# A change to a kernel

A Trainium2 kernel in raw Bass. Each change is traced through the code before it is run; then its result is given, and at the end why.

## The inputs

From the reference program:

~~~python
kernel_name = 'mk_gnn_preln_d4_gnn_r32_be0a08'
~~~

The reference program's inputs, by name, type and shape:

~~~text
x: float32 [3125, 128]
src: int32 [103125]
dst: int32 [103125]
edge_attr_64: float32 [103125, 64]
edge_type_16: int32 [103125]
edge_weight1: float32 [103125, 1]
node_type_8: int32 [3125]
node_vec1: float32 [3125, 1]
L0_gnn_msg_W1: float32 [256, 128]
L0_gnn_msg_b1: float32 [128]
L0_gnn_msg_W2: float32 [128, 128]
L0_gnn_msg_b2: float32 [128]
L0_gnn_upd_W1: float32 [256, 128]
L0_gnn_upd_b1: float32 [128]
L0_gnn_upd_W2: float32 [128, 128]
L0_gnn_upd_b2: float32 [128]
L0_gnn_att_W1: float32 [256, 128]
L0_gnn_att_b1: float32 [128]
L0_gnn_att_W2: float32 [128, 1]
L0_gnn_att_b2: float32 [1]
L0_gnn_glb_W: float32 [128, 128]
L0_gnn_glb_b: float32 [128]
L1_gnn_eps: float32 []
L1_gnn_W1: float32 [128, 128]
L1_gnn_b1: float32 [128]
L1_gnn_gamma: float32 [128]
L1_gnn_beta: float32 [128]
L1_gnn_W2: float32 [128, 128]
L1_gnn_b2: float32 [128]
L2_gnn_type_emb: float32 [8, 128]
L2_gnn_Wk: float32 [256, 128]
L2_gnn_Wq: float32 [256, 128]
L2_gnn_Wv: float32 [256, 128]
L2_gnn_rel_scale: float32 [16, 8]
L2_gnn_Wo: float32 [128, 128]
L2_gnn_bo: float32 [128]
L2_gnn_Wskip: float32 [256, 128]
L2_gnn_gamma: float32 [128]
L2_gnn_beta: float32 [128]
L3_gnn_Wq: float32 [128, 128]
L3_gnn_bq: float32 [128]
L3_gnn_Wk: float32 [128, 128]
L3_gnn_bk: float32 [128]
L3_gnn_Wv: float32 [128, 128]
L3_gnn_bv: float32 [128]
L3_gnn_We: float32 [64, 8]
L3_gnn_be: float32 [8]
L3_gnn_Wc1: float32 [1, 32]
L3_gnn_bc1: float32 [32]
L3_gnn_Wc2: float32 [32, 8]
L3_gnn_bc2: float32 [8]
L3_gnn_Wd1: float32 [1, 16]
L3_gnn_bd1: float32 [16]
L3_gnn_Wd2: float32 [16, 8]
L3_gnn_bd2: float32 [8]
L3_gnn_Wo: float32 [128, 128]
L3_gnn_bo: float32 [128]
L3_gnn_gamma: float32 [128]
L3_gnn_beta: float32 [128]
~~~

## The kernel

This version passes the check below. Parts that the changes do not touch are left out, as marked.

~~~python
import numpy as np
import concourse.bass as bass
from concourse import mybir
from contextlib import ExitStack
f32 = mybir.dt.float32
i32 = mybir.dt.int32
bf16 = mybir.dt.bfloat16
ALU = mybir.AluOpType
ACT = mybir.ActivationFunctionType
AX = mybir.AxisListType
P = 128
N = 3125
E = 103125
F = 128
NB = -(-N // P)
NP = NB * P
H = 8
# ... lines 18 to 20 left out
NV = -(-((E + NB * (P - 1)) // P) // 16) * 16
ROWS = NV * P
PADHI = 30
ds = bass.ds
# ... lines 25 to 35 left out
    def sb(self, name, shape, dt=f32):
        return self.ctx.enter_context(self.nc.sbuf_tensor(name, shape, dt))
    def sem(self, name):
        self.sems.append(self.nc.alloc_semaphore(name=name))
        return self.sems[-1]
# ... lines 41 to 53 left out
    k["ident"] = top.sb("ident", [P, P])
    k["tri"] = top.sb("tri", [P, P])
    k["before"] = top.sb("before", [P, P])
# ... lines 57 to 136 left out
                nc.tensor.transpose(ps[:, t, 0:P], rows[:, t, :], k["ident"][:, :])
                nc.tensor.transpose(ps[:, t, P:2 * P], lo_f[:, t, :], k["ident"][:, :])
                nc.tensor.transpose(ps[:, t, 2 * P:3 * P], rows_s[:, t, :], k["ident"][:, :]).then_inc(turned, 1)
# ... lines 140 to 144 left out
class EdgeTerms:
# ... lines 146 to 166 left out
        self.hots, self.hidden = c.sem("type_hots"), c.sem("dist_hidden")
# ... lines 168 to 195 left out
    def load(self, sp, i, j, whole=True):
        G, b = self.G, j % 2
        at = (i * (4 * G) + j * G) * P
        sp.wait_ge(self.turned, i * 4 + (j + 1))
        if whole:
            sp.dma_start(self.raw[:, b, :, :], self.a["edge_attr_64"][ds(at, G * P), :].rearrange("(c p) f -> p c f", p=P)).then_inc(self.attr_in[b], 16)
        else:
            sp.dma_start(self.raw[:, b, 0, :], self.a["edge_attr_64"][at:at + P, :]).then_inc(self.attr_in[b], 16)
            sp.dma_start(self.raw[0:TAIL, b, 1, :], self.a["edge_attr_64"][at + P:at + P + TAIL, :]).then_inc(self.attr_in[b], 16)
# ... lines 205 to 207 left out
        for row, arrived, first, used in ((self.drow, self.dist_in[h], self.HID0, self.hidden), (self.trow, self.type_in[h], self.TYPE0, self.hots)):
# ... lines 209 to 216 left out
        for row, arrived, tail, first, used in ((self.drow, self.dist_in[0], self.dist_in[2], self.HID0, self.hidden),
                                                (self.trow, self.type_in[0], self.type_in[2], self.TYPE0, self.hots)):
# ... lines 219 to 246 left out
    def turn(self, pe, i, j, whole=True):
        b = j % 2
        pe.wait_ge(self.attr_in[b], i * 32 + (j // 2 * 16 + 16 + (0 if whole else 16)))
        pe.wait_ge(self.moved, i * 4 + (j + 1))
        for pair in range(2 if whole else 1):
            last = self.nc.tensor.transpose(self.ps[:, 6 + b, pair * P:(pair + 1) * P],
                                            self.raw[:, b, 2 * pair:2 * pair + 2, :].rearrange("p c f -> p (c f)"), self.k["ident"][:, :])
        last.then_inc(self.turned, 1)
# ... lines 255 to 268 left out
    def fill(self, act, i, j, whole=True):
        b, near, n = j % 2, slice(self.HID0, self.TYPE0), 2 * P if whole else P
        act.wait_ge(*self.rows_here(self.dist_in, i, j, whole))
        act.wait_ge(self.done, i * 4 + (j + 1))
        self.nc.scalar.activation(self.stack[near, b, :], self.drow[near, j, :], ACT.Relu, bias=self.bd1[near, 0:1],
                                  scale=self.wd1[near, 0:1]).then_inc(self.hidden, 1)
# ... lines 275 to 280 left out
def sort_edges(nc, k, key_col, lo_col, keys, rec, chunk_block, ps, scratch, tag, a, ends, loads, first):
# ... lines 282 to 285 left out
    with ExitStack() as ctx:
# ... lines 287 to 295 left out
        with ExitStack() as ctx2:
# ... lines 297 to 310 left out
            hots = s.sem("hots" + tag)
# ... lines 312 to 379 left out
        with ExitStack() as ctx2:
            s = Core(nc, ctx2)
            tot = s.sb("tot" + tag, [P, NB], i32)
            chunks = s.sb("chunks" + tag, [P, NB])
            upto = s.sb("upto" + tag, [P, NB])
            first = s.sb("first" + tag, [P, NB])
# ... lines 386 to 433 left out
                nc.tensor.matmul(ps[:, 7, 0:NB], k["ident"][0:LOWS, :], pair[:, 0, :], start=True, stop=False)
# ... lines 435 to 439 left out
                nc.tensor.transpose(ps[0:NB, 3, 0:P], first[:, :], k["ident"][:, :]).then_inc(step, 1)
# ... lines 441 to 445 left out
        with ExitStack() as ctx2:
# ... lines 447 to 455 left out
            found = s.sb("found" + tag, [P, 2, G, NB + 2])
# ... lines 457 to 462 left out
            hots, counted, copied, added = s.sem("one_hots" + tag), s.sem("counted" + tag), s.sem("run_copied" + tag), s.sem("counts_added" + tag)
# ... lines 464 to 472 left out
            CH = SLOTS * G
            @block.sync
            def _(sp):
                def load(i, j, n):
                    b = j % 2
                    sp.wait_ge(used, i * 4 + (j + 1))
                    at = (i * CH + j * G) * P
                    sp.dma_start(krow[:, b, 0:n, :], key_row[ds(at, n * P)].rearrange("(o n) -> o n", o=1).to_broadcast([P, n * P]).rearrange("q (c p) -> q c p", p=P)).then_inc(rows_in[b], 16)
                    sp.dma_start(lrow[:, b, 0:n, :], lo_row[ds(at, n * P)].rearrange("(o n) -> o n", o=1).to_broadcast([P, n * P]).rearrange("q (c p) -> q c p", p=P)).then_inc(rows_in[b], 16)
# ... lines 482 to 493 left out
            def _(dve):
# ... lines 495 to 497 left out
                def ahead(i, j, n):
# ... lines 499 to 507 left out
                        last = nc.vector.scalar_tensor_tensor(junk[:, b, g, :], krow[:, b, g, :], key_col[:, ds(at + g, 1)], k["before"][:, :],
                                                              ALU.is_equal, ALU.mult, accum_out=found[:, b, g, NB:NB + 1])
# ... lines 510 to 542 left out
                nc.tensor.matmul(ps[:, 0, 0:G * NB], k["ident"][:, :], start4[:, :], start=True, stop=True, skip_group_check=True)
# ... lines 544 to 547 left out
                def step(i, j, n, after):
                    b = j % 2
                    pe.wait_ge(hots, i * 8 + (2 * j + 1))
                    for g in range(n - 1):
                        done = count(b, g, g + 1, n - 1)
                    done.then_inc(counted, 1)
                    if after is not None:
                        terms.turn(pe, *after)
                    terms.multiply(pe, i, j, kept, n == G)
                    pe.wait_ge(copied, i * 4 + (j + 1))
                    pe.wait_ge(hots, i * 8 + (2 * j + 2))
                    pe.wait_ge(chosen, i * 4 + (j + 1))
                    for g in range(n):
                        done = nc.tensor.matmul(ps[:, 2 + b, g * NB:(g + 1) * NB], hot_lo_t[:, b, g, :], run[:, b, g, :],
                                                start=True, stop=True, skip_group_check=True)
                    done.then_inc(looked, 1)
                    if n == G:
                        for g in range(n):
                            done = count(b, g, 0, g)
                        done.then_inc(added, 1)
# ... lines 568 to 577 left out
                def step(i, j, n, after, again):
                    b = j % 2
                    act.wait_ge(counted, i * 4 + (j + 1))
                    nc.scalar.activation(run[:, b, 0:n, :].rearrange("p g t -> p (g t)"), ps[:, 0, 0:n * NB], ACT.Copy).then_inc(copied, 1)
                    if after is not None:
                        terms.fill(act, *after)
                    if again:
                        for g in range(n):
                            act.wait_ge(sent[j][g], i * 16)
                    nc.scalar.activation(out[:, j, 0:n, 0:2], keys[:, ds(i * CH + j * G, n), :], ACT.Copy).then_inc(named, 1)
                    act.wait_ge(terms.done, i * 4 + (j + 3))
                    nc.scalar.activation(out[:, j, 0:n, 2:W_REC], ps[:, 4 + b, 0:n * 3 * H].rearrange("p (g w) -> p g w", g=n), ACT.Copy).then_inc(kept, 1)
# ... lines 590 to 600 left out
                def step(i, j, n):
                    pool.wait_ge(placed, i * 4 + (j + 1))
                    pool.wait_ge(named, i * 4 + (j + 1))
                    pool.wait_ge(kept, i * 4 + (j + 3))
                    pool.sem_inc(admitted, 1)
                    for g in range(n):
                        nc.gpsimd.indirect_dma_start(rec, bass.IndirectOffsetOnAxis(pos[:, j, g:g + 1], 0),
                                                     out[:, j, g, :], None).then_inc(sent[j][g], 16)
# ... lines 609 to 631 left out
        first = c.sb("first_of", [P, NT])
# ... lines 633 to 732 left out
    first, jobs = [], []
# ... lines 734 to 794 left out
        self.a, self.x_in, self.first, self.jobs, self.rec, self.sums = a, x_in, first, jobs, rec, sums
# ... lines 796 to 844 left out
def wide(ps):
    return ps[:, :, :].rearrange("p b n -> p (b n)")
# ... lines 847 to 851 left out
        self.rows, self.table, self.ps, self.loads = rows, table, ps, loads
# ... lines 853 to 861 left out
        nc, k, ps, SP = self.nc, self.k, self.ps, len(SPANS)
# ... lines 863 to 869 left out
                last = nc.tensor.transpose(ps[:, 1 + n % 2, q * P:(q + 1) * P], self.loads.nodes[:, a // P + q, :], k["ident"][:, :])
# ... lines 871 to 897 left out
        nc, k, ps, SP = self.nc, self.k, self.ps, len(SPANS)
# ... lines 899 to 948 left out
def layernorm(nc, k, xt, out, ps, tag, relu=True, fetch=None):
# ... lines 950 to 1007 left out
def node_rows(nc, k, parts, width, bias, dest, ps, tag, dram=None, later=None):
# ... lines 1009 to 1039 left out
U = 8
ITERS = NV // (2 * U)
WORK = 7
# ... lines 1043 to 1050 left out
def attention_messages(nc, k, w, g, table, ht, ps, tag):
    with ExitStack() as ctx:
# ... lines 1053 to 1068 left out
        hots = c.sem("hots" + tag)
        spread = c.sem("spread" + tag)
        summed, cut, dotted = c.sem("summed" + tag), c.sem("cut" + tag), c.sem("dotted" + tag)
        gated, weighted, added = c.sem("gated" + tag), c.sem("weighted" + tag), c.sem("added" + tag)
        block = ctx.enter_context(nc.Block())
        CH = RING * U
# ... lines 1075 to 1103 left out
        def _(dve):
# ... lines 1105 to 1122 left out
            def weigh(i, j, m):
                if m == 0:
                    dve.wait_ge(gated, i * RING + (j + 3))
                    dve.wait_ge(added, i * CH + (j * U + U))
                for q in (2 * m, 2 * m + 1):
                    nc.vector.tensor_scalar(hot_s[:, j % 2, q, :], k["iota"][:, :], g["loc"][:, ds(i * CH + (j * U + q), 1)],
                                            att[:, j % 2, q:q + 1], ALU.is_equal, ALU.mult).then_inc(weighted, 1)
# ... lines 1130 to 1143 left out
            def step(i, j, n):
                return (i + (j + n) // RING, (j + n) % RING)
# ... lines 1146 to 1168 left out
        def _(pe):
# ... lines 1170 to 1192 left out
            def half_step(now, before):
                if now is not None:
                    blocks = load_blocks(nc, g["block"], now[0] * CH + now[1] * U, U, NB - 1)
# ... lines 1196 to 1211 left out
def collect(nc, k, ps, acc_t, sums, n_sums, tag, scale=None):
# ... lines 1213 to 1233 left out
                last = nc.tensor.transpose(wide(ps)[:, t * P:(t + 1) * P], rows[:, t * P:(t + 1) * P], k["ident"][:, :])
# ... lines 1235 to 1250 left out
class PlaceChunks:
# ... lines 1252 to 1254 left out
        self.near = c.sb("chunk_locs", [P, TILES1, P], bf16)
# ... lines 1256 to 1262 left out
        self.ahead = c.sb("chunks_ahead", [P, 2, TILES1])
# ... lines 1264 to 1268 left out
        self.step, self.placed, self.blocked = c.sem("place_steps"), c.sem("chunks_placed"), c.sem("chunks_blocked")
# ... lines 1270 to 1276 left out
    def load(self, sp):
        full = TILES1 - 1
        sp.wait_ge(self.blanked, 2)
        for row, to in ((self.g["src_row"], self.rows[:, :, 0:P]), (self.g["loc_row"], self.near[:, :, :])):
            sp.dma_start(to[:, 0:full, :], row[0:full * P * P].rearrange("(t v p) -> v t p", v=P, p=P)).then_inc(self.loaded, 16)
            sp.dma_start(to[0:NV - full * P, full, :], row[full * P * P:NV * P].rearrange("(v p) -> v p", p=P)).then_inc(self.loaded, 16)
# ... lines 1283 to 1287 left out
        first, count = g["chunk_first"], g["chunk_count"]
# ... lines 1289 to 1324 left out
class ReadChunks:
# ... lines 1326 to 1332 left out
        self.ps = ps
        self.loaded, self.lined, self.stored = c.sem("slots_loaded"), c.sem("slots_lined"), c.sem("slots_stored")
        self.turned, self.kept = c.sem("slots_turned"), c.sem("slots_kept")
    def load(self, sp):
        sp.dma_start(self.rows[:, :, :], self.order.table.rearrange("(t v) w -> v t w", v=P)).then_inc(self.loaded, 16)
        sp.dma_start(self.line[:, :].rearrange("o (v z) -> o v z", z=1), self.order.table[:, 2 * P:2 * P + 1].rearrange("v (o z) -> o v z", o=1), allow_slow_non_contiguous=True).then_inc(self.lined, 16)
        sp.wait_ge(self.loaded, 16)
        sp.dma_start(self.order.src_row.rearrange("(t v) p -> v t p", v=P), self.rows[:, :, 0:P]).then_inc(self.stored, 16)
        sp.wait_ge(self.stored, 16)
    def part(self, n):
        first = n % 2 * 4
        return n // 2, first, min(4, TILES1 - first)
    def turn(self, pe, n):
        which, first, count = self.part(n)
        pe.wait_ge(self.loaded, 16)
        if n:
            pe.wait_ge(self.kept, n)
        for t in range(count):
            last = self.nc.tensor.transpose(self.ps[:, 7, t * P:(t + 1) * P], self.rows[:, first + t, which * P:(which + 1) * P], self.k["ident"][:, :])
        last.then_inc(self.turned, 1)
    def keep(self, dve, n):
        which, first, count = self.part(n)
# ... lines 1355 to 1425 left out
                last = nc.tensor.matmul(wide(ps)[:, at], bias[:, t, :], k["ident"][:, :], start=False, stop=True)
# ... lines 1427 to 1448 left out
def add_into(nc, xt, terms, tag):
    with ExitStack() as ctx:
        c = Core(nc, ctx)
        added = c.sem("x_added" + tag)
# ... lines 1453 to 1462 left out
        for step in range(STEPS0):
# ... lines 1464 to 1482 left out
def neighbour_adds(nc, k, order, rows, sums, dense, ps, tag):
    with ExitStack() as ctx:
# ... lines 1485 to 1505 left out
        turned, spread, joined = c.sem("dst_hots" + tag), c.sem("src_hots" + tag), c.sem("joined" + tag)
        moved, multiplied, added = c.sem("tally_moved" + tag), c.sem("multiplied" + tag), c.sem("added" + tag)
# ... lines 1508 to 1517 left out
        def _(sp):
            def load(i, h):
                sp.dma_start(srow[:, h, :], order.src_row[ds(half(i, h, SPARSE) + DENSE, SPARSE), :].rearrange("(o c) p -> o (c p)", o=1)
                             .to_broadcast([P, SPARSE * P])).then_inc(rows_in[h], 16)
# ... lines 1522 to 1566 left out
            def step(i, h, first):
                opening = first and h == 0
                if h == 0:
                    locate(i, 0, first)
                    locate(i, 1, first)
                target(i, h, first)
                match(i, h, 0)
                line(i, h, (0, 1), first)
                match(i, h, 1)
                line(i, h, (2, 3), first)
                if h == 0:
                    locate(i, 2, first)
                shift(i, h)
                line(i, h, (4, 5), first)
                place(i, h, first)
                line(i, h, (6, 7), first)
                if h == 0:
                    locate(i, 3, first)
                for t in range(4):
                    if not opening:
                        add(i, h, t)
                    line(i, h, (2 * t + 8, 2 * t + 9), first)
# ... lines 1589 to 1622 left out
            def step(i, h, first):
                opening = first and h == 0
                if not opening:
                    take_tally(i, h, first and h == 1)
                    if h == 1:
                        own_rows(i)
                keep(i, h, 0, opening)
                keep(i, h, 1, opening)
                take(i, h, 0, first)
                take(i, h, 1, first)
# ... lines 1633 to 1673 left out
                nc.tensor.matmul(ps[:, 7, 0:F], k["ident"][:, :], flat[:, ds(blocks_at(i * GROUP, 1)[0] * F, F)],
                                 start=True, stop=True, skip_group_check=True).then_inc(fetched, 1)
# ... lines 1676 to 1684 left out
            def step(i, h, first):
                opening = first and h == 0
                if h == 1:
                    fetch(i, first)
                mine = blocks_at(half(i, h, SPARSE) + DENSE, 8)
                count(i, h, 0, opening)
                count(i, h, 1, opening)
                for v in range(GROUP):
                    visit(i, h, v, opening)
                    if v % 2 == 1 and v < 8 and not opening:
                        multiply(i, h, v // 2, first)
                    if v == 3:
                        total(i, h, 0, mine[0:4], opening)
                    if v == 9:
                        total(i, h, 1, mine[4:8], False)
# ... lines 1700 to 1713 left out
            def step(i, h, first):
                pool.wait_ge(placed, half(i, h, 1) + 1)
                for q in range(QUADS):
                    pool.wait_ge(made, quad(i, h, q + 1))
                    for t in range(TABLES):
                        if not (first and h == 0 and q == 0):
                            pool.wait_ge(sent[t], i * (32 * QUADS) + 16 * (h * QUADS + q))
                        pool.sem_inc(admitted, 1)
                        nc.gpsimd.indirect_dma_start(sums[t], bass.IndirectOffsetOnAxis(idx[:, h, 4 * q + t:4 * q + t + 1], 0),
                                                     out[:, h, 4 * q + t, :], None, compute_op=ALU.add).then_inc(sent[t], 16)
# ... lines 1724 to 1730 left out
def gin_nodes(nc, k, w, sums, ht, dense, acc_t, xt, ps):
    LEFT = N - SPANS[-1][0]
    with ExitStack() as ctx:
# ... lines 1734 to 1742 left out
        scale = c.sb("gin_scale", [P, 1])
# ... lines 1744 to 1746 left out
        made, kept, step, rooted = c.sem("gin_made"), c.sem("gin_kept"), c.sem("gin_steps"), c.sem("gin_rooted")
# ... lines 1748 to 1802 left out
        def _(act):
# ... lines 1804 to 1806 left out
            nc.scalar.activation(root[:, :], var[:, :], ACT.Sqrt, bias=k["eps"][:, 0:1], scale=1.0 / N).then_inc(rooted, 1)
            act.wait_ge(step, 7)
            for a, b in SPANS:
                nc.scalar.activation(sq[:, a:b], cen[:, a:b], ACT.Relu, bias=offset[:, 0:1], scale=scale[:, 0:1]).then_inc(cut, 1)
        @block.tensor
        def _(pe):
            def turn(s):
                a, b = SPANS[s]
                pe.wait_ge(joined, s + 1)
                for t in range(a // P, b // P):
                    last = nc.tensor.transpose(ps[:, s, t * P - a:(t + 1) * P - a], part[:, 0, t, :], k["ident"][:, :])
                last.then_inc(turned, 1)
# ... lines 1819 to 1838 left out
def edge_products(nc, k, g, table, wide_row, here, width, got, spool, ps, tag, terms=None):
    with ExitStack() as ctx:
# ... lines 1841 to 1847 left out
        indexed, admitted, hots, spread = c.sem("indexed" + tag), c.sem("adm" + tag), c.sem("hots" + tag), c.sem("spread" + tag)
        multiplied, summed = c.sem("multiplied" + tag), c.sem("headed" + tag)
# ... lines 1850 to 1854 left out
        CH = 2 * U
        PR = U // 2
        @block.sync
        def _(sp):
            with sp.Fori(0, ITERS) as i:
                for j in range(2):
                    sp.wait_ge(hots, i * 2 + (j + 1))
# ... lines 1862 to 1879 left out
        def _(pool):
            def gather(i, j, again):
# ... lines 1882 to 1884 left out
                for q in range(U):
                    if q % 2 == 0:
                        pool.wait_ge(multiplied, i * (2 * PR) + (j * PR + q // 2 + 1))
# ... lines 1888 to 1896 left out
        def _(dve):
            dve.sem_inc(hots, 2)
            dve.sem_inc(multiplied, 2 * PR)
            for j in range(2):
                nc.vector.tensor_copy(idx[:, j, :], g["src"][:, j * U:(j + 1) * U]).then_inc(indexed, 1)
            def one_hots(i, j):
                dve.wait_ge(rows_in[j], i * 16 + 16)
                dve.wait_ge(spread, i * (2 * PR) + (j * PR + PR))
                nc.vector.tensor_scalar(hot_t[:, j, :], rows[:, j, :], k["part"][:, 0:1], None, ALU.is_equal).then_inc(hots, 1)
            def combine(i, j):
                at = i * CH + j * U
                def heads(m):
                    dve.wait_ge(multiplied, i * (2 * PR) + (2 * PR + j * PR + m + 1))
                    nc.vector.tensor_reduce(got[:, ds(at + 2 * m, 2), 0, :], prod[:, j, 2 * m:2 * m + 2, :].rearrange("p q (h d) -> p q h d", h=H),
                                            AX.X, ALU.add).then_inc(summed, 1)
                for m in range(PR):
                    for q in (2 * m, 2 * m + 1):
                        dve.wait_ge(gathered[j][q], i * 16 + 16)
                    dve.wait_ge(spread, i * (2 * PR) + (2 * PR + j * PR + m + 1))
                    bank = ps[:, WORK, 0:2 * width].rearrange("p (q f) -> p q f", q=2)
                    if extra:
                        nc.vector.tensor_copy(got[:, ds(at + 2 * m, 2), 1, :], bank[:, :, F:width])
                    nc.vector.tensor_tensor(prod[:, j, 2 * m:2 * m + 2, :], there[:, j, 2 * m:2 * m + 2, 0:F], bank[:, :, 0:F],
                                            ALU.mult).then_inc(multiplied, 1)
# ... lines 1921 to 1925 left out
            with dve.Fori(0, ITERS - 1) as i:
# ... lines 1927 to 1934 left out
        def _(pe):
            pe.sem_inc(spread, 2 * PR)
            def target_rows(i, j):
                blocks = load_blocks(nc, g["block"], i * CH + j * U, U, NB - 1)
                pe.wait_ge(hots, i * 2 + (j + 3))
                for m in range(PR):
                    pe.wait_ge(multiplied, i * (2 * PR) + (2 * PR + j * PR + m))
                    for q in (2 * m, 2 * m + 1):
                        last = nc.tensor.matmul(ps[:, WORK, (q % 2) * width:(q % 2 + 1) * width], hot_t[:, j, q * P:(q + 1) * P],
                                                here[:, :, :].rearrange("p t f -> p (t f)")[:, ds(blocks[q] * width, width)],
                                                start=True, stop=True, skip_group_check=True)
                    last.then_inc(spread, 1)
            with pe.Fori(0, ITERS) as i:
# ... lines 1948 to 1952 left out
def hgt_pass(nc, k, g, table, query, rec, low, ps):
    tag = "2"
    GROUPS = RING * LOOPS
    with ExitStack() as ctx:
        c = Core(nc, ctx)
        here = c.sb("here" + tag, [P, NB, F])
        idx = c.sb("idx" + tag, [P, RING, U], i32)
        there = c.sb("there" + tag, [P, RING, U, 2 * F])
# ... lines 1961 to 1966 stand in the diff
        rel = c.sb("rel" + tag, [P, 2, U, H])
        ex = c.sb("ex" + tag, [P, 2, U, H])
        empty = c.sb("empty", [P, NV])
        most = c.sb("group_most" + tag, [P, 2])
        found = c.sb("found_most" + tag, [P, 2])
        shift = c.sb("shift" + tag, [P, 2])
        fade = c.sb("fade" + tag, [P, 2])
# ... lines 1974 to 1977 left out
        admitted, landed, hots, spread = c.sem("adm" + tag), c.sem("landed" + tag), c.sem("hots" + tag), c.sem("spread" + tag)
        multiplied, summed = c.sem("multiplied" + tag), c.sem("headed" + tag)
# ... lines 1980 to 1986 stand in the diff
        rel_in = [c.sem(f"rel_in{j}" + tag) for j in range(2)]
        block = ctx.enter_context(nc.Block())
        CH = RING * U
        HALF = U // 2
        records = rec.rearrange("(p v) w -> p v w", p=P)[:, :, 2 + 2 * H:2 + 3 * H]
        @block.sync
        def _(sp):
            for j in range(RING):
                sp.dma_start(idx[:, j, :], g["src"][:, j * U:(j + 1) * U]).then_inc(indexed[j], 16)
            with sp.Fori(0, LOOPS) as i:
                for j in range(RING):
                    sp.wait_ge(hots, i * RING + (j + 1))
# ... lines 1999 to 2006 left out
            for j in range(2):
                sp.wait_ge(rel_in[j], 16 * LOOPS * RING // 2)
            for j in range(RING):
                sp.wait_ge(indexed[j], 16 * (LOOPS + 1))
        @block.gpsimd
        def _(pool):
            with pool.Fori(0, LOOPS) as i:
# ... lines 2014 to 2021 left out
        def _(dve):
            dve.sem_inc(hots, 2)
            dve.sem_inc(scaled, 2)
            dve.sem_inc(placed, RING * PIECES)
            nc.vector.memset(shift[:, :], FAR).then_inc(prepared, 1)
            nc.vector.memset(low[:, :], FAR).then_inc(prepared, 1)
            nc.vector.tensor_scalar(empty[:, :], g["loc"][:, :], 0.0, -FAR, ALU.is_lt, ALU.mult).then_inc(prepared, 1)
            nc.vector.tensor_copy(begun[:, :], g["block"][:, :].rearrange("o (n u) -> o n u", u=U)[:, :, 0]).then_inc(prepared, 1)
# ... lines 2030 to 2033 left out
            nc.vector.tensor_copy(begun_all[:, :], ps[:, WORK, 0:GROUPS]).then_inc(prepared, 1)
            dve.wait_ge(prepared, 5)
            nc.vector.tensor_tensor(passed[:, :, :], k["iota"][:, None, 0:NB].to_broadcast([P, GROUPS, NB]),
                                    begun_all[:, :].rearrange("p (n o) -> p n o", o=1).to_broadcast([P, GROUPS, NB]), ALU.is_lt).then_inc(prepared, 1)
            dve.wait_ge(prepared, 6)
            nc.vector.tensor_scalar(passed[:, :, :], passed[:, :, :], 2 * FAR, FAR, ALU.mult, ALU.subtract).then_inc(prepared, 1)
            dve.wait_ge(prepared, 7)
            def targets(i, j):
                dve.wait_ge(rows_in[j % 2], i * (RING // 2 * 16) + (j // 2 * 16 + 16))
                for at in range(0, U * P, PIECE * P):
                    last = nc.vector.tensor_scalar(hot_t[:, j % 2, at:at + PIECE * P], rows[:, j % 2, at:at + PIECE * P], k["part"][:, 0:1], None, ALU.is_equal)
                last.then_inc(hots, 1)
# ... lines 2046 to 2054 stand in the diff
                dve.wait_ge(multiplied, i * (2 * RING) + (2 * j + 2))
                if not first:
                    dve.wait_ge(weighed, i * RING + (j - 1))
                nc.vector.tensor_reduce(dots[:, b, :, :], prod[:, b, :, :].rearrange("p q (h d) -> p q h d", h=H), AX.X, ALU.add).then_inc(summed, 1)
# ... lines 2059 to 2065 left out
                nc.vector.tensor_reduce(most[:, b:b + 1], dots[:, b, :, :], AX.XY, ALU.max).then_inc(topped, 1)
            def places(i, j, first):
                if not first:
                    dve.wait_ge(added, i * RING + (j - 1))
                for q in range(0, U, PIECE):
                    nc.vector.tensor_tensor(hot_s[:, j % 2, q:q + PIECE, :], k["iota"][:, None, :].to_broadcast([P, PIECE, P]),
                                            g["loc"][:, ds(i * CH + (j * U + q), PIECE)].rearrange("p (c o) -> p c o", o=1).to_broadcast([P, PIECE, P]), ALU.is_equal)
            def running(i, j, first):
                b = j % 2
                dve.wait_ge(turned, i * RING + (j + 1))
                nc.vector.tensor_reduce(found[:, b:b + 1], ps[:, WORK, 0:P], AX.X, ALU.max).then_inc(reduced, 1)
                dve.wait_ge(reduced, i * RING + (j + 1))
                if not first:
                    dve.wait_ge(faded, i * RING + j)
                nc.vector.scalar_tensor_tensor(shift[:, b:b + 1], found[:, b:b + 1], -1.0, shift[:, 1 - b:2 - b], ALU.mult, ALU.min).then_inc(shifted, 1)
                dve.wait_ge(shifted, i * RING + (j + 1))
                nc.vector.scalar_tensor_tensor(low[:, :], passed[:, ds(i * RING + j, 1), :].rearrange("p o t -> p (o t)"), shift[:, b:b + 1], low[:, :],
# ... lines 2083 to 2090 left out
            def group(now, before, ahead, early):
                if now is not None:
                    product(*now, 0)
                if before is not None:
                    places(*before, early)
                    running(*before, early)
                    values(*before)
                if now is not None:
                    product(*now, 1)
                    logits(*now, early)
                if ahead is not None:
                    targets(*ahead)
            def after(i, j, n):
                return (i + (j + n) // RING, (j + n) % RING)
            targets(0, 0)
            targets(0, 1)
            for j in range(RING):
                group((0, j), (0, j - 1) if j else None, after(0, j, 2), j <= 2)
            with dve.Fori(1, LOOPS - 1) as i:
                for j in range(RING):
                    group((i, j), after(i, j, -1), after(i, j, 2), False)
            for j in range(RING):
                group((LOOPS - 1, j), after(LOOPS - 1, j, -1), after(LOOPS - 1, j, 2) if j + 2 < RING else None, False)
# ... lines 2114 to 2121 stand in the diff
                act.wait_ge(shifted, i * RING + (j + 1))
                if n is None or n >= 2:
# ... lines 2124 to 2142 stand in the diff
                if t >= 7:
                    pe.wait_ge(row_kept, t - 6)
                for n, (xt, wt) in enumerate(query):
# ... lines 2146 to 2148 left out
            zero_accumulators(nc, k, ps)
            pe.wait_ge(prepared, 4)
            nc.tensor.matmul(ps[:, WORK, 0:GROUPS], k["ones"][0:1, :], begun[:, :], start=True, stop=True).then_inc(starts, 1)
# ... lines 2152 to 2165 stand in the diff
                if chunks[0] == 0:
                    pe.wait_ge(rescaled, i * RING + (j + 1))
                for q in chunks:
                    if q % PIECE == 0:
                        pe.wait_ge(placed, i * (RING * PIECES) + ((j + RING) * PIECES + q // PIECE + 1))
                    nc.tensor.matmul(wide(ps)[:, ds(blocks[q] * F, F)], hot_s[:, j % 2, q, :], msg[:, j % 2, q, :],
                                     start=False, stop=True, skip_group_check=True)
                    last = nc.tensor.matmul(wide(ps)[:, ds(blocks[q] * H + NP, H)], hot_s[:, j % 2, q, :], ex[:, j % 2, q, :],
                                            start=False, stop=True, skip_group_check=True)
                if chunks[-1] == U - 1:
# ... lines 2176 to 2210 stand in the diff
        last_low = c.sb("last_low", [P, 1])
        block = ctx.enter_context(nc.Block())
        @block.vector
        def _(dve):
            nc.vector.tensor_reduce(last_low[:, :], low[:, :], AX.X, ALU.min).then_inc(lowest, 1)
        @block.scalar
        def _(act):
            act.wait_ge(lowest, 1)
            nc.scalar.activation(low[:, :], low[:, :], ACT.Exp, bias=last_low[:, 0:1], scale=-1.0)
def project(nc, k, parts, bias, add, out, ps, tag):
    with ExitStack() as ctx:
# ... lines 2222 to 2225 left out
        def _(pe):
            for a, b in SPANS:
                for n, (wt, xt) in enumerate(parts):
                    last = nc.tensor.matmul(wide(ps)[:, a:b], wt, xt[:, a:b], start=n == 0, stop=n == len(parts) - 1)
            last.then_inc(made, 1)
        @block.vector
        def _(dve):
            dve.wait_ge(made, 1)
            if add is None:
                nc.vector.tensor_scalar(out[:, :], wide(ps)[:, 0:NP], bias, None, ALU.add)
            else:
                nc.vector.scalar_tensor_tensor(out[:, :], wide(ps)[:, 0:NP], bias, add[:, :], ALU.add, ALU.add)
# ... lines 2238 to 2240 left out
        step, done = c.sem("elu_steps"), c.sem("elu_exp")
# ... lines 2242 to 2255 left out
def close_layer2(nc, k, w, low, ht, tet, xt, ids, ids_in, gid, ps):
    with ExitStack() as ctx:
# ... lines 2258 to 2272 left out
        step, w_turned, w_kept, w_made, w_ready = c.sem("share_steps"), c.sem("cw_turned"), c.sem("cw_kept"), c.sem("cw_made"), c.sem("cw_ready")
# ... lines 2274 to 2284 left out
        def _(dve):
            factor = low[:, :].rearrange("p (t o) -> p t o", o=1).to_broadcast([P, NB, H])
            per_head = sums[:, :].rearrange("p (t h) -> p t h", h=H)
            nc.vector.tensor_copy(sums[:, :], wide(ps)[:, NP:NP + NB * H]).then_inc(step, 1)
# ... lines 2289 to 2324 left out
                last = nc.tensor.transpose(ps[:, 7, n * F:(n + 1) * F], weight[:, :], k["ident"][:, :])
# ... lines 2326 to 2335 left out
                        last = nc.tensor.transpose(ps[:, n, q * P:(q + 1) * P], rows[:, n % 2, q * P:(q + 1) * P], k["ident"][:, :])
# ... lines 2337 to 2353 left out
        def _(act):
            nc.scalar.preload_act_table_set("natural_log_exp_and_others")
            act.wait_ge(w_turned, 1)
            nc.scalar.activation(w_t[:, :], ps[:, 7, 0:3 * F], ACT.Copy).then_inc(w_kept, 1)
            act.wait_ge(w_made, 1)
            nc.scalar.activation(w_c[:, :], ps[:, 7, 0:3 * F], ACT.Copy).then_inc(w_ready, 1)
            nc.scalar.activation(bo_c[:, :], ps[:, 7, 3 * F:3 * F + 1], ACT.Copy).then_inc(w_ready, 1)
# ... lines 2361 to 2390 left out
def norm_rows(nc, k, xt, ht, groups, ps, tag, fetch=None):
# ... lines 2392 to 2402 left out
        first = [sum(4 * width for _, width, _, _, _ in groups[:n]) for n in range(GR)]
# ... lines 2404 to 2501 left out
RING = 4
LOOPS = NV // (RING * U)
# ... lines 2504 to 2507 left out
def edge_scores(nc, k, g, table, rec, ids, ids_in, here, run, most, total, spool, ps):
    WIDTH = F + H
    with ExitStack() as ctx:
# ... lines 2511 to 2523 left out
        fade = c.sb("fade", [P, 2, P])
# ... lines 2525 to 2538 left out
        hots, spread, multiplied, reduced = c.sem("hots3"), c.sem("spread3p"), c.sem("multiplied3"), c.sem("headed3")
        added, scaled, scored, flipped = c.sem("term_added3"), c.sem("cons_scaled3"), c.sem("scored3"), c.sem("flipped3")
# ... lines 2541 to 2544 left out
        lowered, gapped, faded, lifted = c.sem("whole_lowered"), c.sem("gap_made"), c.sem("fade_made"), c.sem("gaps_lifted")
# ... lines 2546 to 2710 left out
        def _(pe):
# ... lines 2712 to 2715 left out
            def target_rows(i, j):
                blocks = load_blocks(nc, order, i * (RING * U) + j * U, U, NB - 1)
# ... lines 2718 to 2729 left out
                nc.tensor.transpose(ps[:, 4 + n % 2, 0:P], score[:, n % 2, :], k["ident"][:, :]).then_inc(flipped, 1)
# ... lines 2731 to 2735 left out
                nc.tensor.transpose(ps[:, 6 + n, 0:P], most[:, n, 1:P + 1], k["ident"][:, :])
                nc.tensor.transpose(ps[:, 6 + n, P:2 * P], total[:, n, 1:P + 1], k["ident"][:, :]).then_inc(turned_back, 1)
# ... lines 2738 to 2770 left out
def last_stage(nc, k, w, run, spool, ht, xt, out, ps):
    LAST = N - (NB - 1) * P
    VALS = 2 * H
    with ExitStack() as ctx:
# ... lines 2775 to 2790 left out
        scale = c.sb("joint_scale", [P, 2, NB, H])
# ... lines 2792 to 2800 left out
        ends_turned, line_step, lifted, spread = c.sem("ends_turned"), c.sem("line_steps"), c.sem("line_lifted"), c.sem("carry_spread")
        found, node_step, node_lifted, massed = c.sem("runs_found"), c.sem("node_steps"), c.sem("node_lifted"), c.sem("massed")
# ... lines 2803 to 2808 left out
        blocks = [range(a // P, b // P) for a, b in SPANS]
# ... lines 2810 to 2817 left out
                last = nc.tensor.transpose(ps[0:1, 7, n * P:(n + 1) * P], col, k["ident"][:, :])
# ... lines 2819 to 2841 left out
                        last = nc.tensor.transpose(ps[:, n, q * P:(q + 1) * P], agg[:, n % 2, q, :], k["ident"][:, :])
# ... lines 2843 to 2858 left out
                        last = nc.tensor.matmul(ps[:, s, q * P:(q + 1) * P], k["ident"][0:4, q:q + 1].to_broadcast([4, P]), root[:, s % 2, :], start=True, stop=True,
                                                skip_group_check=True)
# ... lines 2861 to 2865 left out
                        last = nc.tensor.transpose(ps[:, s, q * P:(q + 1) * P], fin[:, t * P:(t + 1) * P], k["ident"][:, :])
# ... lines 2867 to 2991 left out
def layer3(nc, k, w, g, rec, table, xt, ids, ids_in, out, ps):
    with ExitStack() as ctx:
# ... lines 2994 to 2998 left out
        most = c.sb("run_most", [P, 2, P + 1])
# ... lines 3000 to 3078 left out
~~~

## The check

Each version is built for the chip and then run in the instruction-level simulator with its race detector on. The run must end, and the outputs must be finite and agree with the reference within bounds. A version can fail by a data race, a semaphore race, a deadlock, NaN or inf, wrong values, a read of memory that it has not written, or a refusal by the build. The simulator fills memory that was never written with NaN and refuses most reads of bytes that still belong to an earlier tile. The race detector takes semaphore waits and drains, with what follows from them, as order. Queue order serves between TensorE's matmuls and transposes, except in the row-tile case below; on another engine it does not order a compute instruction's write after an earlier compute instruction's read, whatever the distance. It also counts as data races, when nothing orders them, two engines on one PSUM bank and 32-partition quadrant, reads included; two matmuls from different row tiles of one tiling mode into one bank and quadrant; and two Pool instructions in which different Q7 cores both read or both write the same 16 partitions, the cores being counted from each operand's start partition. A wait on an engine's compute instruction covers its earlier compute instructions. Most reads of SBUF or PSUM bytes last written under another tensor's name are refused, padding included.

## Change 1, to the kernel above

~~~diff
--- before.py
+++ after.py
@@ -1961,6 +1961,7 @@
         rows = c.sb("locrows" + tag, [P, 2, U * P], bf16)
         hot_t = c.sb("hot_t" + tag, [P, 2, U * P])
         hot_s = c.sb("hot_s" + tag, [P, 2, U, P])
+        near = c.sb("near" + tag, [P, 2, U, F])
         prod = c.sb("prod" + tag, [P, 2, U, F])
         msg = c.sb("msg" + tag, [P, 2, U, F])
         dots = c.sb("dots" + tag, [P, 2, U, H])
@@ -1980,7 +1981,7 @@
         scaled, masked, topped, turned = c.sem("rel_scaled" + tag), c.sem("masked" + tag), c.sem("topped" + tag), c.sem("most_turned" + tag)
         reduced, shifted, faded, weighed = c.sem("most_reduced" + tag), c.sem("shifted" + tag), c.sem("faded" + tag), c.sem("weighed" + tag)
         rescaled, placed, added, lowered = c.sem("rescaled" + tag), c.sem("msg_placed" + tag), c.sem("added" + tag), c.sem("lowered" + tag)
-        prepared, starts = c.sem("prepared" + tag), c.sem("starts_spread" + tag)
+        prepared, starts, copied = c.sem("prepared" + tag), c.sem("starts_spread" + tag), c.sem("near_copied" + tag)
         gathered = [[c.sem(f"fetched{j}_{q}_" + tag) for q in range(U)] for j in range(RING)]
         indexed = [c.sem(f"indexed{j}" + tag) for j in range(RING)]
         rows_in = [c.sem(f"rin{j}" + tag) for j in range(2)]
@@ -2046,9 +2047,9 @@
             def product(i, j, h):
                 for q in range(h * HALF, (h + 1) * HALF):
                     dve.wait_ge(gathered[j][q], i * 16 + 16)
-                dve.wait_ge(spread, i * (2 * RING) + (2 * j + h + 1))
+                dve.wait_ge(copied, i * (2 * RING) + (2 * j + h + 1))
                 nc.vector.tensor_tensor(prod[:, j % 2, h * HALF:(h + 1) * HALF, :], there[:, j, h * HALF:(h + 1) * HALF, 0:F],
-                                        ps[:, WORK, :].rearrange("p (q f) -> p q f", q=HALF), ALU.mult).then_inc(multiplied, 1)
+                                        near[:, j % 2, h * HALF:(h + 1) * HALF, :], ALU.mult).then_inc(multiplied, 1)
             def logits(i, j, first):
                 at = i * CH + j * U
                 b = j % 2
@@ -2114,8 +2115,24 @@
             group(None, (LOOPS - 1, RING - 1), None, False)
         @block.scalar
         def _(act):
+            def copy_half(i, j, h, first):
+                act.wait_ge(spread, i * (2 * RING) + (2 * j + h + 1))
+                if not first:
+                    act.wait_ge(multiplied, i * (2 * RING) + (2 * j + h - 3))
+                nc.scalar.activation(near[:, j % 2, h * HALF:(h + 1) * HALF, :], ps[:, WORK, :].rearrange("p (q f) -> p q f", q=HALF),
+                                     ACT.Copy).then_inc(copied, 1)
+            def step(before, ahead, n):
+                if before is not None:
+                    rescale = weigh(*before, n)
+                if ahead is not None:
+                    copy_half(*ahead, 0, n is not None and n < 1)
+                if before is not None:
+                    rescale()
+                if ahead is not None:
+                    copy_half(*ahead, 1, n is not None and n < 1)
             def weigh(i, j, n):
                 b = j % 2
+                n = None if n is None else n - 1
                 now = nc.values_load_multi_w_load_instructions(g["block"][0:1, ds(i * CH + j * U, 1)], engines=[mybir.EngineType.Activation],
                                                                min_val=0, max_val=NB - 1, skip_runtime_bounds_check_because=
                                                                "sort_edges counts the node blocks begun: 1 to NB, less one")[1]
@@ -2124,19 +2141,28 @@
                     act.wait_ge(added, i * RING + (j - 1))
                 nc.scalar.activation(ex[:, b, :, :], dots[:, b, :, :], ACT.Exp, bias=shift[:, b:b + 1]).then_inc(weighed, 1)
                 nc.scalar.activation(fade[:, b:b + 1], shift[:, 1 - b:2 - b], ACT.Exp, bias=shift[:, b:b + 1], scale=-1.0).then_inc(faded, 1)
-                act.wait_ge(faded, i * RING + (j + 1))
-                if n is None or n >= 1:
-                    act.wait_ge(added, i * RING + j)
-                acc = wide(ps)[:, ds(now[0] * F, F)]
-                tot = wide(ps)[:, ds(now[0] * H + NP, H)]
-                nc.scalar.activation(acc, acc, ACT.Copy, scale=fade[:, b:b + 1])
-                nc.scalar.activation(tot, tot, ACT.Copy, scale=fade[:, b:b + 1]).then_inc(rescaled, 1)
+                def rescale():
+                    act.wait_ge(faded, i * RING + (j + 1))
+                    if n is None or n >= 1:
+                        act.wait_ge(added, i * RING + j)
+                    acc = wide(ps)[:, ds(now[0] * F, F)]
+                    tot = wide(ps)[:, ds(now[0] * H + NP, H)]
+                    nc.scalar.activation(acc, acc, ACT.Copy, scale=fade[:, b:b + 1])
+                    nc.scalar.activation(tot, tot, ACT.Copy, scale=fade[:, b:b + 1]).then_inc(rescaled, 1)
+                return rescale
+            def after(i, j, n):
+                return (i + (j + n) // RING, (j + n) % RING)
             act.wait_ge(starts, 1)
+            copy_half(0, 0, 0, True)
+            copy_half(0, 0, 1, True)
             for j in range(RING):
-                weigh(0, j, j)
-            with act.Fori(1, LOOPS) as i:
+                step((0, j - 1) if j else None, after(0, j, 1), j)
+            with act.Fori(1, LOOPS - 1) as i:
                 for j in range(RING):
-                    weigh(i, j, None)
+                    step(after(i, j, -1), after(i, j, 1), None)
+            for j in range(RING):
+                step(after(LOOPS - 1, j, -1), after(LOOPS - 1, j, 1) if j + 1 < RING else None, None)
+            step((LOOPS - 1, RING - 1), None, None)
         @block.tensor
         def _(pe):
             for t in range(NB):
@@ -2152,14 +2178,15 @@
             pe.wait_ge(prepared, 5)
             def target_half(i, j, blocks, h, first):
                 if not first:
-                    pe.wait_ge(multiplied, i * (2 * RING) + (2 * j + h))
+                    pe.wait_ge(copied, i * (2 * RING) + (2 * j + h))
                 for q in range(h * HALF, (h + 1) * HALF):
                     last = nc.tensor.matmul(ps[:, WORK, (q % HALF) * F:(q % HALF + 1) * F], hot_t[:, j % 2, q * P:(q + 1) * P],
                                             here[:, :, :].rearrange("p t f -> p (t f)")[:, ds(blocks[q] * F, F)],
                                             start=True, stop=True, skip_group_check=True)
                 last.then_inc(spread, 1)
-            def turn(i, j):
+            def turn(i, j, more):
                 pe.wait_ge(topped, i * RING + (j + 1))
+                pe.wait_ge(copied, i * (2 * RING) + (2 * j + 4 if more else 2 * j + 2))
                 nc.tensor.matmul(ps[:, WORK, 0:P], most[:, j % 2:j % 2 + 1].to_broadcast([P, P]), k["ident"][:, :],
                                  start=True, stop=True, skip_group_check=True).then_inc(turned, 1)
             def add(i, j, blocks, chunks):
@@ -2176,35 +2203,39 @@
                     last.then_inc(added, 1)
             def load(i, j):
                 return load_blocks(nc, g["block"], i * CH + j * U, U, NB - 1)
-            def group(now, before, older, first):
-                if now is not None:
-                    blocks = load(*now)
-                    pe.wait_ge(hots, now[0] * RING + (now[1] + 3))
-                    target_half(*now, blocks, 0, first)
+            def group(ahead, before, older, more=True):
                 if older is not None:
                     olds = load(*older)
                     add(*older, olds, (0,))
                 if before is not None:
-                    if now is not None:
-                        pe.wait_ge(multiplied, now[0] * (2 * RING) + (2 * now[1] + 1))
-                    turn(*before)
+                    turn(*before, more)
+                if ahead is not None:
+                    blocks = load(*ahead)
+                    pe.wait_ge(hots, ahead[0] * RING + (ahead[1] + 3))
+                    if before is not None:
+                        pe.wait_ge(reduced, before[0] * RING + (before[1] + 1))
+                    target_half(*ahead, blocks, 0, False)
                 if older is not None:
                     add(*older, olds, (1,))
-                if now is not None:
-                    if before is not None:
-                        pe.wait_ge(reduced, before[0] * RING + (before[1] + 1))
-                    target_half(*now, blocks, 1, False)
+                if ahead is not None:
+                    target_half(*ahead, blocks, 1, False)
                 if older is not None:
                     add(*older, olds, (2, 3, 4, 5, 6, 7))
             def after(i, j, n):
                 return (i + (j + n) // RING, (j + n) % RING)
+            blocks = load(0, 0)
+            pe.wait_ge(hots, 3)
+            target_half(0, 0, blocks, 0, True)
+            target_half(0, 0, blocks, 1, False)
             for j in range(RING):
-                group((0, j), (0, j - 1) if j else None, (0, j - 2) if j >= 2 else None, j == 0)
-            with pe.Fori(1, LOOPS) as i:
+                group(after(0, j, 1), (0, j - 1) if j else None, (0, j - 2) if j >= 2 else None)
+            with pe.Fori(1, LOOPS - 1) as i:
                 for j in range(RING):
-                    group((i, j), after(i, j, -1), after(i, j, -2), False)
+                    group(after(i, j, 1), after(i, j, -1), after(i, j, -2))
+            for j in range(RING):
+                group(after(LOOPS - 1, j, 1) if j + 1 < RING else None, after(LOOPS - 1, j, -1), after(LOOPS - 1, j, -2))
             group(None, (LOOPS - 1, RING - 1), (LOOPS - 1, RING - 2), False)
-            group(None, None, (LOOPS - 1, RING - 1), False)
+            group(None, None, (LOOPS - 1, RING - 1))
     with ExitStack() as ctx:
         c = Core(nc, ctx)
         lowest, ready = c.sem("lowest"), c.sem("factors_ready")
~~~

### Trace

1. The hunks in order.
 - Hunk 1: new SBUF buffer `near` [P,2,U,F] fp32, 2·8·128·4 = 8192 bytes per partition.
 - Hunk 2: new semaphore `copied`.
 - Hunk 3: `product` waits on `copied` and reads `near` in place of bank 7 (`WORK`).
 - Hunk 4: ACT gains `copy_half` and `step`; `weigh` shifts n by one.
 - Hunk 5: the PSUM rescale becomes a returned `rescale`. The ACT loops become a prologue, Fori(1, LOOPS-1), and a tail.
 - Hunk 6: `target_half` waits on `copied`; `turn` gains a `copied` wait.
 - Hunk 7: the PE group now makes target rows one group ahead, with a new prologue and tail.

2. Constants: NV = 832, LOOPS = 26, GROUPS = 104. Accumulators cover columns 0 to 3399, which are banks 0 to 6. Bank 7 holds target rows, the `turn` result and the early `starts` result. Printed SBUF of this function: here 12800, there 32768, rows 4096, hot_t, hot_s, near, prod and msg 8192 each, empty 3328, passed 104·25·4 = 10400, and small ones. That is near 106,000 bytes of about 212,992. Callers' tensors are not printed, so the total cannot be formed.

3. Index range. PE makes targets (0,0) in the prologue, (0,1)…(1,0) in the first static loop, (i,1)…(i+1,0) for i = 1..24, and (25,1)…(25,3) in the tail. ACT copies the same list. Total halves 208, and DVE consumes 208. `turn` and `add` cover groups 0..103: the tail's j=3 does turn (25,2) and add (25,1), then come turn (25,3) with add (25,2), then add (25,3). ACT weighs (0,0)…(0,2), then through (24,2) in the Fori, then (24,3)…(25,2), then (25,3). The counts agree.

4. First trips. `hots` starts at 2; targets(0,0) makes 3, which meets `wait_ge(hots, 3)`. PE half 0 gives spread 1; ACT copies, copied 1; PE half 1 waits copied ≥ 1, spread 2, copied 2. Group j=0: hots ≥ 4, copied ≥ 2, spread 3; then copied ≥ 3, spread 4. ACT's step at n=0 has no `before` and copies both halves into near[1], copied 4. No `multiplied` wait is needed there, as near[1] has had no reader.

5. Group j=1: turn(0,0) waits topped 1 and copied 0+0+4 = 4. Can a target copy still be reading bank 7? No: four copies are all that have been made. Then `reduced` ≥ 1 and copied ≥ 4 precede target (0,2). ACT step n=1 does ex and fade of (0,0), then the copy (0,2,0) with multiplied ≥ 4+0−3 = 1, the product (0,0,0) that read near[0] half 0. Half 1 waits multiplied ≥ 2. Both match the slot reused.

6. Does a cycle form in the middle? Let PE be at group j.
 - add(j−2, chunk 0) needs rescaled j−1, from ACT step j−1. That step first copies (j,0), whose spread came in PE group j−1.
 - Its rescale needs added ≥ j−2, the adds of j−3, also finished in PE group j−1.
 - turn(j−1) needs topped j, from DVE group j−1, which needs copied up to 2j (ACT step j−2) and turned j−1. It also needs copied 2j+2, the last copy of ACT step j−1. All are available.
 - target (j+1) half 0 needs hots j+4, where targets(j+1) give 2+j+2, and reduced j. DVE reaches running(j−1) after product(j,0), needing copied 2j+1, and places(j−1), needing added j−2. Both exist.

7. The tight part is the rest of that group. PE half 1 of j+1 waits copied 2j+3. ACT step j gives it before `rescale()`, while rescale(j−1) waits added ≥ j−1, which PE raises only after that half 1 and add(j−2). Had the rescale come before the first copy this would lock. The code calls `copy_half(*ahead, 0, …)` first, so PE goes on, added reaches j−1, rescale runs, and half 1 is copied. `weigh` before it waits shifted j, given by running(j−1), and added j−2. Its results feed DVE values(j−1). The unseen lines of `values` are unchanged, and an `ex` from step j is ready without any target half of j+1. No cycle.

8. Bank 7 overlaps:
 - Half 1 of a target waits for the copy of half 0.
 - turn(j−1) waits for the copy of (j, half 1).
 - The next target waits `reduced` of that turn, and ACT's next copy waits on spread, so ACT and DVE never read together.
 - Where `ahead` is None, does turn (25,3) overwrite what running (25,2) reads? It waits topped 104, from logits(25,3), which DVE issues after waiting `reduced` for (25,2). Ordered.
 - The early `begun_all` read is closed by `pe.wait_ge(prepared, 5)`.

The Trainium skill counts a bank and quadrant as the collision unit, reads included; these waits cover the whole bank.

9. Tail counts: j=3 of the tail, turn (25,2) with more=True, waits 200+4+4 = 208. The last turn, (25,3) with more=False, waits 200+6+2 = 208. ACT's total is 208, so neither hangs.

10. hot_t reuse: DVE targets(j+2) overwrites the slot PE read for group j. DVE no longer waits on spread. However, product(j,1) waits copied 2j+2, and that copy follows `act.wait_ge(spread, 2j+2)`, so PE's reads are ordered by way of ACT. Closed.

11. ACT's own reuse. weigh(j) writes fade[b], read by rescale(j−2). ACT queue order is not enough for the detector. weigh(j) waits added ≥ j−1; add(j−2) waited rescaled j−1, whose increment sits on the second rescale instruction and covers the first. For early groups, n−1 equals before's j: n ≥ 2 starts at (0,2), which is the first reuse. rescale's n ≥ 1 test starts at (0,1). Is rescale (0,0) ordered after the zeroing? `wait_ge(starts, 1)` covers the PE work issued ahead of it.

12. Accumulator banks: rescale(j−1) runs after added j−1. PE's next accumulator matmul is add(j−1, chunk 0) behind rescaled j. Between them PE touches no accumulator bank. No meeting.

13. Operand legality: the ACT copy reads 512 fp32 of one PSUM bank as [P,4,128] and writes a matching SBUF slice. `product` has two SBUF inputs, both from partition 0, so the quadrant hazard in the Trainium skill's VectorE page does not arise. Each near slice is written in full before its product. `rescale` is returned before use; inner names resolve at call time. The registers behind `now` and `olds` live across other instructions. The lines of `load_blocks` are left out, but two block sets were live together before as well.

14. Weighing. No fault was found in order, counts or indices. The riskiest new access is the ACT read of bank 7 beside `turn`, closed by `pe.wait_ge(copied, … 2 * j + 4 …)`. The tightest wait cycle is broken by the first copy preceding `rescale()`. The residual doubt is the unprinted SBUF total with 8 KiB more. The version is expected to pass.

Verdict before the run: it passes the check (chance of passing: 87 in 100).

### Result

The version passed the check.

## Why change 1 passed

A near version failed with a data race:

~~~text
PsumBankConflict: PSUM bank conflict (core 0): PE WRITE(ps) and the earlier DVE READ(ps) both use PSUM bank 6, partitions 0-31, and nothing orders them: the earlier instruction is DVE instruction #9803 and engine PE is only synchronized with DVE instructions through #9797.
Prior Instruction I-13184 : DVE TensorReduce wait:S[most_turned2]>=2 out=[dt.float32@found_most2_set+1:[[2, 128], [1, 1]]] in=[dt.float32@ps_set+3400:[[4096, 128], [1, 128]]] op=AluOpType.max axis=AxisListType.X  update:S[most_reduced2]++1
[cut]
~~~

From that version to this one (the hunks that bear on the fault; one other is left out):

~~~diff
--- before.py
+++ after.py
@@ -1983,5 +1983,4 @@
         rescaled, placed, added, lowered = c.sem("rescaled" + tag), c.sem("msg_placed" + tag), c.sem("added" + tag), c.sem("lowered" + tag)
         prepared, starts, copied = c.sem("prepared" + tag), c.sem("starts_spread" + tag), c.sem("near_copied" + tag)
-        TURN = NP + NB * H
         gathered = [[c.sem(f"fetched{j}_{q}_" + tag) for q in range(U)] for j in range(RING)]
         indexed = [c.sem(f"indexed{j}" + tag) for j in range(RING)]
@@ -2076,5 +2075,5 @@
                 b = j % 2
                 dve.wait_ge(turned, i * RING + (j + 1))
-                nc.vector.tensor_reduce(found[:, b:b + 1], wide(ps)[:, TURN:TURN + P], AX.X, ALU.max).then_inc(reduced, 1)
+                nc.vector.tensor_reduce(found[:, b:b + 1], ps[:, WORK, 0:P], AX.X, ALU.max).then_inc(reduced, 1)
                 dve.wait_ge(reduced, i * RING + (j + 1))
                 if not first:
@@ -2186,9 +2185,8 @@
                                             start=True, stop=True, skip_group_check=True)
                 last.then_inc(spread, 1)
-            def turn(i, j, first):
+            def turn(i, j, more):
                 pe.wait_ge(topped, i * RING + (j + 1))
-                if not first:
-                    pe.wait_ge(reduced, i * RING + j)
-                nc.tensor.matmul(wide(ps)[:, TURN:TURN + P], most[:, j % 2:j % 2 + 1].to_broadcast([P, P]), k["ident"][:, :],
+                pe.wait_ge(copied, i * (2 * RING) + (2 * j + 4 if more else 2 * j + 2))
+                nc.tensor.matmul(ps[:, WORK, 0:P], most[:, j % 2:j % 2 + 1].to_broadcast([P, P]), k["ident"][:, :],
                                  start=True, stop=True, skip_group_check=True).then_inc(turned, 1)
             def add(i, j, blocks, chunks):
@@ -2206,13 +2204,15 @@
             def load(i, j):
                 return load_blocks(nc, g["block"], i * CH + j * U, U, NB - 1)
-            def group(ahead, before, older, first):
+            def group(ahead, before, older, more=True):
                 if older is not None:
                     olds = load(*older)
                     add(*older, olds, (0,))
                 if before is not None:
-                    turn(*before, first)
+                    turn(*before, more)
                 if ahead is not None:
                     blocks = load(*ahead)
                     pe.wait_ge(hots, ahead[0] * RING + (ahead[1] + 3))
+                    if before is not None:
+                        pe.wait_ge(reduced, before[0] * RING + (before[1] + 1))
                     target_half(*ahead, blocks, 0, False)
                 if older is not None:
~~~

The place most easily broken is where the `turn` result lives. PE writes it and DVE reduces it, and accumulator matmuls in banks 0 to 6 follow on PE. Here it sits in `ps[:, WORK, 0:P]`, bank 7, which holds no accumulator. `turn` first waits `copied` up to `2 * j + 4`, so ACT has emptied both halves of the target rows. `pe.wait_ge(reduced, before[0] * RING + (before[1] + 1))` then holds the next target rows until DVE has reduced.

The near version put it at `TURN = NP + NB * H` = 3200 + 200 = 3400. Columns 3072 to 3583 are bank 6, which also holds the `tot` sums from column 3200. Its only `reduced` wait on PE stood before the next `turn`, for the earlier reduction. In the message, the reduce behind `most_turned2>=2` reads `ps_set+3400`, and a PE write to bank 6 is not ordered after it. The PE instruction is not named. It is likely a totals matmul of `add(0, ...)` chunk 1, issued after `turn(0, 1)`.

The deciding rule is one bank and 32-partition quadrant per engine at a time, even at disjoint columns. It is in the message and in the Trainium skill's PSUM page, so bank choice matters as much as columns. This version on a chip: not run.

The trace in hindsight. Step 8 decided it: it walks bank 7 through copy, `turn`, `reduced` and the next target rows, and closes the tail, where no target rows follow, through `topped` 104. Steps 6 and 7 close the wait cycle, and the recounted values hold: copied 2j+2 for `turn` of j−1, copied 2j+3 for half 1 of j+1, 208 in both last turns. Step 12 holds too, but it concerns ACT's rescale against PE; what the near version lacked was an order between DVE's reduce of the `turn` result and PE's next accumulator matmul in the same bank, which step 8 makes needless by showing that result in bank 7. Step 2 could not form the SBUF total, and step 13 leaned on the left-out `load_blocks`; the build and run settle both for the simulator. Step 7 took the unseen lines of `values` as unchanged.

To carry over. When a small PSUM result moves or a consumer changes engine, list every user of that whole bank and quadrant, not only of the columns, and find the wait between the last reader and each engine's next write there.
